# A change to a kernel

A Trainium2 kernel in raw Bass for eight cores. Each change is traced through the code before it is run; then its result is given, and at the end why.

## The inputs

From the reference program:

~~~python
kernel_name = 'mk_recurrent_d1_jaxref_1024_2a0748'
def setup_inputs(seed: int = 0):
    np.random.seed(seed)
    _w = jnp.asarray
    def _L0_attn_setup():
        import math
        import jax, jax.numpy as jnp
        import numpy as np
        NUM_HEADS = 8
        ATTN_STD = np.array([1.0, 2.0, 4.0, 8.0, 1.0, 2.0, 4.0, 8.0], dtype=np.float32)
        ATTN_OFFSET = np.array([-1.0, -2.0, -4.0, -8.0, -1.0, -2.0, -4.0, -8.0], dtype=np.float32)
        def _gaussian_attn_weights(qlen, dtype):
            stds = jnp.asarray(ATTN_STD, dtype=dtype)[:, None, None]
            offs = jnp.asarray(ATTN_OFFSET, dtype=dtype)[:, None, None]
            q = jnp.arange(qlen, dtype=dtype)[None, :, None]
            k = jnp.arange(qlen, dtype=dtype)[None, None, :]
            dist = k - q - offs
            inv_norm = 1.0 / (stds * math.sqrt(2.0 * math.pi))
            return inv_norm * jnp.exp(-0.5 * (dist / stds) ** 2)
        key = jax.random.key(seed)
        k1, k2, k3 = jax.random.split(key, 3)
        B, L, D = (2, 2048, 1024)
        values = jax.random.normal(k1, (B, L, D), dtype=jnp.float32)
        input_weights = 0.02 * jax.random.normal(k2, (D, D), dtype=jnp.float32)
        output_weight = 0.02 * jax.random.normal(k3, (D, D), dtype=jnp.float32)
        return {'values': values, 'input_weights': input_weights, 'output_weight': output_weight}
    _L0_attn_in = _L0_attn_setup()
    def _L0_ffn_setup():
        import jax, jax.numpy as jnp
        import numpy as np
        NUM_EXPERTS = 8
        HIDDEN = 1024
        FFN = 4096
        BATCH = 2
        SEQ = 2048
        key = jax.random.key(seed)
        k_x, k_g, k_u, k_d = jax.random.split(key, 4)
        scale_in = 1.0 / np.sqrt(HIDDEN)
        scale_mid = 1.0 / np.sqrt(FFN)
        return {'hidden_states': jax.random.normal(k_x, (BATCH, SEQ, HIDDEN), dtype=jnp.float32), 'Wg': jax.random.normal(k_g, (NUM_EXPERTS, HIDDEN, FFN), dtype=jnp.float32) * scale_in, 'Wu': jax.random.normal(k_u, (NUM_EXPERTS, HIDDEN, FFN), dtype=jnp.float32) * scale_in, 'Wd': jax.random.normal(k_d, (NUM_EXPERTS, FFN, HIDDEN), dtype=jnp.float32) * scale_mid}
    _L0_ffn_in = _L0_ffn_setup()
    _d = {
        "L0_attn_values": _L0_attn_in["values"],
        "L0_attn_input_weights": _L0_attn_in["input_weights"],
        "L0_attn_output_weight": _L0_attn_in["output_weight"],
        "L0_ffn_Wg": _L0_ffn_in["Wg"],
        "L0_ffn_Wu": _L0_ffn_in["Wu"],
        "L0_ffn_Wd": _L0_ffn_in["Wd"],
    }
    _x0 = _d["L0_attn_values"]
    _d["L0_attn_values"] = jax.random.normal(jax.random.fold_in(jax.random.key(seed), 1), (2, 8192, 1024), dtype=_x0.dtype)
    del _x0
    return _d
~~~

## The kernel

This version passes the check below.

~~~python
import numpy as np
from contextlib import ExitStack
import concourse.bass as bass
import concourse.mybir as mybir
from concourse.bass_utils import run_bass_kernel_spmd
F32 = mybir.dt.float32
F16 = mybir.dt.float16
BF16 = mybir.dt.bfloat16
I32 = mybir.dt.int32
AF = mybir.ActivationFunctionType
ALU = mybir.AluOpType
D = 1024
JC = 8
F = 4096
E = 8
R = 2048
HALO = 128
NT = (R + 2 * HALO) // 128
NM = R // 128
QB = 4
NH = 8
NS = 4
LO = [14, 28, 54, 108]
HI = [144, 160, 190, 252]
PW = [LO[s] + HI[s] for s in range(NS)]
PO = [sum(PW[:s]) for s in range(NS)]
A11, A12, A22, S1, S2, S3, S4 = range(7)
B11, B21, B22, T3, T1, T2, T4 = range(7)
PRODUCTS = [("a", A11, B11, True), ("c", S3, T3, True), ("a", S2, T2, False), ("b", A12, B21, True),
            ("a", S1, T1, False), ("c", A22, T4, False), ("a", S4, B22, False)]
GPC = 4
NP = 2
NG = E * F // 256
NQ = NG // GPC
LAST = NP * NG + 2 * NP * NQ - 1
NGU = 4
NHS = GPC + 1
UNITS = []
for _c in range(NP * NQ):
    UNITS.append(("U", _c // NQ, _c % NQ, 0))
    if _c:
        UNITS += [("D", (_c - 1) // NQ, (_c - 1) % NQ, _j) for _j in range(2)]
    UNITS += [("U", _c // NQ, _c % NQ, _g) for _g in range(1, GPC)]
UNITS += [("D", NP - 1, NQ - 1, _j) for _j in range(2)]
AT = {_u: _k for _k, _u in enumerate(UNITS)}
N_U, N_AF, N_PL = [0], [0], [0]
for _u in UNITS:
    N_U.append(N_U[-1] + (_u[0] == "U"))
    N_AF.append(N_AF[-1] + (1 if _u[0] == "U" else 2))
    N_PL.append(N_PL[-1] + (3 if _u[0] == "U" else 6))
FINALS = []
_k = AT["D", 0, NQ - 1, 1]
for _f, (_after, _who) in enumerate([(_k, "V"), (_k, "V"), (_k + 1, "V"), (_k + 1, "G"),
                                     (_k + 2, "G"), (_k + 3, "G"), (_k + 4, "V"), (_k + 4, "G")]):
    FINALS.append((0, 2 * (_f // 4) + _f % 2 + 4 * (_f % 4 // 2), AT["D", 0, NQ - 1, _f // 4], _after, _who))
_k = AT["D", NP - 1, NQ - 1, 1]
for _f, _who in enumerate(["VG", "VG", "VG", "VG", "VG", "VP", "VP", "VP"]):
    FINALS.append((1, 2 * (_f // 4) + _f % 2 + 4 * (_f % 4 // 2), AT["D", 1, NQ - 1, _f // 4], _k, _who))
F1 = 8
STORED = [0, 1, 2, 3, 4, 5, 6, 7, 8, 9, 10, 13, 11, 14, 12, 15]
N_FV = [2 * sum("V" in t[4] for t in FINALS[:_f + 1]) for _f in range(16)]
N_FG = [2 * sum("G" in t[4] for t in FINALS[:_f + 1]) for _f in range(16)]
V_ORDER = [("T", 0), ("T", 1), ("V", 0, 0, 0), ("T", 2), ("V", 1, 0, 0), ("T", 3), ("V", 2, 0, 0), ("V", 3, 0, 0)]
V_ORDER += [("V", _i, 0, 1) for _i in range(4)] + [("T", 4)] + [("V", _i, 1, None) for _i in range(4)]
V_ORDER += [("T", 5)]
for _i in range(4, NT):
    V_ORDER.append(("V", _i, 0, None))
    if _i + 2 < NT:
        V_ORDER.append(("T", _i + 2))
    V_ORDER.append(("V", _i, 1, None))
class Mem:
    pass
def group(unit):
    return unit[1] * NG + unit[2] * GPC + unit[3]
def chunk(unit):
    return unit[1] * NQ + unit[2]
def finals_after(k, who):
    return [f for f, t in enumerate(FINALS) if t[3] == k and who in t[4]]
def att_cols(qb, h, kt):
    s = h % NS
    k0 = 128 * kt - 512 * qb
    a, b = max(0, k0 - LO[s]), min(512, k0 + HI[s])
    return a, b, PO[s] + a - (k0 - LO[s])
def pool_program(nc, m):
    g = nc.gpsimd
    g.memset(m.ident[:, :], 0.0).then_inc(m.s_const, 1)
    g.wait_ge(m.s_const, 1)
    g.affine_select(out=m.ident[:, :], in_=m.ident[:, :], compare_op=ALU.not_equal, fill=1.0, base=0,
                    pattern=[[-1, 128]], channel_multiplier=1).then_inc(m.s_const, 1)
    g.memset(m.eps_c[:, :], 1e-5).then_inc(m.s_const, 1)
    for iq in range(4):
        g.dma_start(m.wiT[:, iq, :, :], m.wi_h[iq]).then_inc(m.s_wi[iq], 16)
    g.iota(m.io_i[:, :], pattern=[[-1, PW[3]]], base=LO[3], channel_multiplier=1).then_inc(m.s_io, 1)
    g.wait_ge(m.s_io, 1)
    g.tensor_copy(m.io_f[:, :], m.io_i[:, :]).then_inc(m.s_io, 1)
    g.wait_ge(m.s_xn, 10)
    g.dma_start(m.woT[:, :, :], m.wo_h[:, :, :]).then_inc(m.s_wo, 16)
    def load_gu(n):
        g.dma_start(m.gu_raw(n), m.wgu_h[n % NG]).then_inc(m.s_gu[n % NGU], 16)
    def load_wd(n):
        for r in (T3, B11, B22, B21):
            g.dma_start(m.wd(r), m.wd_h[n % NQ, r]).then_inc(m.s_wd[r], 16)
    g.wait_ge(m.s_xn, NT)
    g.wait_ge(m.s_tp, NT)
    load_gu(0)
    load_gu(1)
    g.wait_ge(m.s_v, 2 * NT)
    load_wd(0)
    g.wait_ge(m.s_s, NM)
    load_gu(2)
    load_gu(3)
    def final_sums(f):
        ps, t, _, _, who = FINALS[f]
        g.wait_ge(m.s_fl[m.place(f)], 32 * m.uses(f))
        for dh in range(2):
            cols = slice(512 * dh, 512 * (dh + 1))
            y = m.g_sb[:, t, cols]
            if who == "G":
                g.wait_ge(m.s_fs, 2 * f + dh + 1)
                g.tensor_tensor(y, y, m.sf(f)[:, cols], op=ALU.mult).then_inc(m.s_fx[1], 1)
                g.wait_ge(m.s_fx[1], 2 * sum(u[4] == "G" for u in FINALS[:f]) + dh + 1)
            else:
                g.wait_ge(m.s_fv, N_FV[f] - 1 + dh)
            g.tensor_tensor(y, y, m.xf(f)[:, cols], op=ALU.add).then_inc(m.s_fg, 1)
    for k, unit in enumerate(UNITS):
        if k == LAST:
            final_sums(F1)
        if unit[0] == "U":
            n = group(unit)
            if n == 2:
                for b in range(4):
                    g.wait_ge(m.s_sst[b], 16 * (NM // 4))
            for i, (blk, tg, tu) in enumerate(((A11, 0, 1), (A22, 2, 3), (S3, 4, 5))):
                g.wait_ge(m.s_sl, 4 * N_U[k] + i + 1)
                g.wait_ge(m.s_c, 6 * k + 2 * i + 2)
                g.tensor_tensor(m.H(blk, n), m.tmp[:, tg, :], m.tmp[:, tu, :], op=ALU.mult).then_inc(m.s_pl, 1)
            if n + NGU < NP * NG:
                g.wait_ge(m.s_pr, 14 * (k + 1))
                load_gu(n + NGU)
        else:
            first = unit[2] == 0
            if first and unit[1]:
                for b in range(2):
                    g.wait_ge(m.s_out[b], 16 * (2 * unit[3] + 2))
            for i, (th, dh) in enumerate(((0, 0), (1, 1), (1, 0))):
                for x in range(2):
                    y = m.g_sb[:, 4 * th + 2 * unit[3] + x, 512 * dh:512 * (dh + 1)]
                    g.wait_ge(m.s_c, 6 * k + 2 * i + x + 1)
                    if first:
                        g.tensor_copy(y, m.tmp[:, 2 * i + x, :]).then_inc(m.s_pl, 1)
                    else:
                        g.tensor_tensor(y, y, m.tmp[:, 2 * i + x, :], op=ALU.add).then_inc(m.s_pl, 1)
            if unit[3] == 1 and chunk(unit) + 1 < NP * NQ:
                g.wait_ge(m.s_pr, 14 * (k + 1))
                load_wd(chunk(unit) + 1)
        for f in finals_after(k, "G"):
            if f != F1:
                final_sums(f)
def sync_program(nc, m):
    s = nc.sync
    for i in range(NT):
        if i >= 4:
            s.wait_ge(m.s_xn, i - 3)
        s.dma_start(m.x_t[:, i % 4, :], m.x_h[128 * i:128 * (i + 1), :]).then_inc(m.s_x[i % 4], 16)
    for t in range(NM):
        s.wait_ge(m.s_se, t + 1)
        s.dma_start(m.s_h[128 * t:128 * (t + 1), :], m.s_st(t)).then_inc(m.s_sst[t % 4], 16)
    def load(f):
        r0 = 1024 * FINALS[f][0] + 128 * FINALS[f][1]
        s.dma_start(m.sf(f), m.s_h[r0:r0 + 128, :]).then_inc(m.s_fl[m.place(f)], 16)
        s.dma_start(m.xf(f), m.x_h[HALO + r0:HALO + r0 + 128, :]).then_inc(m.s_fl[m.place(f)], 16)
    def store(f):
        ps, t, _, _, who = FINALS[f]
        r0 = 1024 * ps + 128 * t
        if "G" in who:
            s.wait_ge(m.s_fg, N_FG[f])
        else:
            s.wait_ge(m.s_fv, N_FV[f])
        s.dma_start(m.out_h[r0:r0 + 128, :], m.g_sb[:, t, :]).then_inc(m.s_out[f % 2], 16)
    for b in range(4):
        s.wait_ge(m.s_sst[b], 16 * (NM // 4))
    s.wait_ge(m.s_pr, 14 * (AT["U", 0, NQ - 1, GPC - 1] + 1))
    load(0)
    load(1)
    for f in range(F1):
        store(f)
        load(f + 2)
    for f in range(F1 + 2, 16):
        s.wait_ge(m.s_pr, 14 * (AT["U", NP - 1, NQ - 1, min(f - F1 - 2, GPC - 1)] + 1))
        load(f)
    for f in STORED[F1:]:
        store(f)
    for b in range(2):
        s.wait_ge(m.s_out[b], 16 * 8)
def act_program(nc, m):
    a = nc.scalar
    def tables():
        a.wait_ge(m.s_io, 2)
        for s in range(NS):
            std = float(2 ** s)
            inv_norm = 1.0 / (std * np.sqrt(2.0 * np.pi))
            o = LO[3] - LO[s]
            if s:
                a.wait_ge(m.s_pt, 3 * s)
            a.activation(m.ptmp[:, 0:PW[s]], m.io_f[:, o:o + PW[s]], AF.Square,
                         bias=1.0, scale=1.0 / std).then_inc(m.s_pt, 1)
            a.wait_ge(m.s_pt, 3 * s + 1)
            a.activation(m.ptmp[:, 0:PW[s]], m.ptmp[:, 0:PW[s]], AF.Exp, scale=-0.5).then_inc(m.s_pt, 1)
            a.wait_ge(m.s_pt, 3 * s + 2)
            a.mul(m.ptab[:, PO[s]:PO[s] + PW[s]], m.ptmp[:, 0:PW[s]], inv_norm).then_inc(m.s_pt, 1)
    def sqrt(i):
        if i == 0:
            a.wait_ge(m.s_const, 3)
        a.wait_ge(m.s_ag, i + 1)
        a.activation(m.st(i)[:, 2:3], m.st(i)[:, 1:2], AF.Sqrt,
                     bias=m.eps_c[:, 0:1], scale=1.0).then_inc(m.s_sq, 1)
    n_sq, v = 0, 0
    for item in V_ORDER:
        if item == ("T", 8):
            tables()
        if item[0] == "T":
            i = item[1]
            while n_sq < min(NT, i + 3):
                sqrt(n_sq)
                n_sq += 1
            a.wait_ge(m.s_tp, i + 1)
            a.activation(m.xT_tile(i), m.bank_16(6 + i % 2).rearrange("p (a f) -> p a f", a=JC),
                         AF.Copy).then_inc(m.s_xT, 1)
        elif item[3] != 0:
            _, i, ih, _ = item
            a.wait_ge(m.s_v, v + 1)
            a.activation(m.vtok(i)[:, 512 * ih:512 * (ih + 1)], m.bank(v % 4), AF.Copy).then_inc(m.s_vt, 1)
            v += 1
    for b in range(0, NH * QB, 2):
        h, qb = b % NH, b // NH
        a.wait_ge(m.s_at, b + 1)
        a.activation(m.attT[:, h, 512 * qb:512 * (qb + 1)], m.bank(b % 4), AF.Copy).then_inc(m.s_ae[0], 1)
    for t in range(NM):
        a.wait_ge(m.s_s, t + 1)
        if t >= 4:
            a.wait_ge(m.s_sst[t % 4], 16 * (t // 4))
        a.activation(m.s_st(t), m.bank(4 + 2 * (t % 2), 1024), AF.Copy).then_inc(m.s_se, 1)
    def final_silu(f, dh):
        ps, t, k, _, who = FINALS[f]
        x, i = t % 2, [[0, None], [2, 1]][t // 4][dh]
        if i is None:
            a.wait_ge(m.s_af, N_AF[k] + x + 1)
        else:
            a.wait_ge(m.s_pl, N_PL[k] + 2 * i + x + 1)
        y = m.g_sb[:, t, 512 * dh:512 * (dh + 1)]
        if f < F1:
            a.activation(y, y, AF.Silu).then_inc(m.s_fs, 1)
            return
        q = 2 * (f - F1) + dh
        if 2 <= q < 4:
            a.wait_ge(m.s_c, 6 * LAST + 2)
        elif 4 <= q < 6:
            a.wait_ge(m.s_c, 6 * LAST + 6)
        elif q >= 6:
            a.wait_ge(m.s_fv, N_FV[F1 - 1] + q - 5)
        a.activation(m.fb(q), y, AF.Silu).then_inc(m.s_fs, 1)
    for k, unit in enumerate(UNITS):
        for i, bank in enumerate((m.a, m.c, m.a)):
            for x in range(2):
                if k:
                    step = i + 1 if UNITS[k - 1][0] == "U" else 2 * i + x + 1
                    a.wait_ge(m.s_pl, N_PL[k - 1] + step)
                    if 2 * i + x == 2 and UNITS[k - 1][0] == "U":
                        a.wait_ge(m.s_af, N_AF[k])
                a.wait_ge(m.s_pr, 14 * k + 2 * i + x + 1)
                a.activation(m.tmp[:, 2 * i + x, :], bank(k, x), AF.Copy).then_inc(m.s_sn, 1)
            if k == LAST and i == 1:
                a.wait_ge(m.s_af, N_AF[k])
                final_silu(F1, 0)
                final_silu(F1, 1)
        if unit[0] == "U":
            for i in range(3):
                a.wait_ge(m.s_c, 6 * k + 2 * i + 1)
                a.activation(m.tmp[:, 2 * i, :], m.tmp[:, 2 * i, :], AF.Silu).then_inc(m.s_sl, 1)
            a.wait_ge(m.s_pr, 14 * k + 13)
            a.wait_ge(m.s_pl, N_PL[k] + 2)
            a.activation(m.tmp[:, 2, :], m.a(k, 0), AF.Silu).then_inc(m.s_sl, 1)
        for f, t in enumerate(FINALS):
            if t[3] == k and f != F1:
                final_silu(f, 0)
                final_silu(f, 1)
def dve_program(nc, m):
    v = nc.vector
    def stats(i):
        v.wait_ge(m.s_x[i % 4], 16 * (i // 4 + 1))
        v.bn_stats(m.st(i)[:, 4:10], m.x_t[:, i % 4, 0:512]).then_inc(m.s_bn, 1)
        v.bn_stats(m.st(i)[:, 10:16], m.x_t[:, i % 4, 512:1024]).then_inc(m.s_bn, 1)
        v.wait_ge(m.s_bn, 2 * i + 2)
        v.bn_aggr(m.st(i)[:, 0:2], m.st(i)[:, 4:16]).then_inc(m.s_ag, 1)
    stats(0)
    for i in range(NT):
        if i + 1 < NT:
            stats(i + 1)
        v.wait_ge(m.s_sq, i + 1)
        v.reciprocal(m.st(i)[:, 3:4], m.st(i)[:, 2:3]).then_inc(m.s_rc, 1)
        v.wait_ge(m.s_rc, i + 1)
        if i >= 2:
            v.wait_ge(m.s_tp, i - 1)
        v.tensor_scalar(m.xn_b[:, i % 2, :], m.x_t[:, i % 4, :], m.st(i)[:, 0:1], m.st(i)[:, 3:4],
                        op0=ALU.subtract, op1=ALU.mult).then_inc(m.s_xn, 1)
    for b in range(1, NH * QB, 2):
        h, qb = b % NH, b // NH
        v.wait_ge(m.s_at, b + 1)
        v.tensor_copy(m.attT[:, h, 512 * qb:512 * (qb + 1)], m.bank(b % 4)).then_inc(m.s_ae[1], 1)
    def x_sum(r, ps):
        a21 = m.xT[:, ps, 0:4, 512:1024]
        if r == S1:
            v.tensor_tensor(m.X(S1, ps), a21, m.X(A22, ps), op=ALU.add).then_inc(m.s_xs, 1)
        elif r == S3:
            v.wait_ge(m.s_xs, 4 * ps + 1)
            v.tensor_tensor(m.X(S3, ps), m.X(A11, ps), a21, op=ALU.subtract).then_inc(m.s_xs, 1)
        elif r == S2:
            v.wait_ge(m.s_xs, 4 * ps + 1)
            v.tensor_tensor(m.X(S2, ps), m.X(S1, ps), m.X(A11, ps), op=ALU.subtract).then_inc(m.s_xs, 1)
        else:
            v.wait_ge(m.s_xs, 4 * ps + 3)
            v.tensor_tensor(m.X(S4, ps), m.X(A12, ps), m.X(S2, ps), op=ALU.subtract).then_inc(m.s_xs, 1)
    def gu_sums(n):
        w = lambda r: m.gu_sb[:, n % NGU, 1024 * r:1024 * (r + 1)]
        v.wait_ge(m.s_gu[n % NGU], 16 * (n // NGU + 1))
        v.tensor_tensor(w(T1), w(T3), w(B11), op=ALU.subtract).then_inc(m.s_cg, 1)
        v.wait_ge(m.s_cg, 4 * n + 1)
        v.tensor_tensor(w(T3), w(B22), w(T3), op=ALU.subtract).then_inc(m.s_cg, 1)
        v.tensor_tensor(w(T2), w(B22), w(T1), op=ALU.subtract).then_inc(m.s_cg, 1)
        v.wait_ge(m.s_cg, 4 * n + 3)
        v.tensor_tensor(w(T4), w(B21), w(T2), op=ALU.subtract).then_inc(m.s_cg, 1)
    def wd_sums(n, half):
        if half == 0:
            for r in (T3, B11, B22, B21):
                v.wait_ge(m.s_wd[r], 16 * (n + 1))
            v.tensor_tensor(m.wd(T1), m.wd(T3), m.wd(B11), op=ALU.subtract).then_inc(m.s_cw, 1)
            v.wait_ge(m.s_cw, 4 * n + 1)
            v.tensor_tensor(m.wd(T3), m.wd(B22), m.wd(T3), op=ALU.subtract).then_inc(m.s_cw, 1)
        else:
            v.tensor_tensor(m.wd(T2), m.wd(B22), m.wd(T1), op=ALU.subtract).then_inc(m.s_cw, 1)
            v.wait_ge(m.s_cw, 4 * n + 3)
            v.tensor_tensor(m.wd(T4), m.wd(B21), m.wd(T2), op=ALU.subtract).then_inc(m.s_cw, 1)
    v.wait_ge(m.s_at, NH * QB)
    for r in (S1, S3, S2, S4):
        x_sum(r, 0)
    gu_sums(0)
    gu_sums(1)
    def final_sums(f):
        ps, t, _, _, who = FINALS[f]
        v.wait_ge(m.s_fl[m.place(f)], 32 * m.uses(f))
        col = [slice(0, 512), slice(512, 1024)]
        y = [m.g_sb[:, t, c] for c in col]
        g = y if f < F1 else [m.fb(2 * (f - F1) + dh) for dh in range(2)]
        n = 2 * sum(u[4] in ("V", "VP") for u in FINALS[:f])
        for dh in range(2):
            v.wait_ge(m.s_fs, 2 * f + dh + 1)
            if who == "VG":
                v.tensor_tensor(y[dh], g[dh], m.sf(f)[:, col[dh]], op=ALU.mult).then_inc(m.s_fv, 1)
            else:
                v.tensor_tensor(g[dh], g[dh], m.sf(f)[:, col[dh]], op=ALU.mult).then_inc(m.s_fx[0], 1)
        if who != "VG":
            for dh in range(2):
                v.wait_ge(m.s_fx[0], n + dh + 1)
                v.tensor_tensor(y[dh], g[dh], m.xf(f)[:, col[dh]], op=ALU.add).then_inc(m.s_fv, 1)
    for k, unit in enumerate(UNITS):
        if k == LAST:
            final_sums(F1)
        turn = unit == ("U", 0, NQ - 1, GPC - 1)
        for i, bank in enumerate((m.b, m.a, m.c)):
            for x in range(2):
                t = m.tmp[:, 2 * i + x, :]
                v.wait_ge(m.s_sn, 6 * k + 2 * i + x + 1)
                v.wait_ge(m.s_pr, 14 * k + 7 + 2 * i + x)
                v.tensor_tensor(t, t, bank(k, x), op=ALU.add).then_inc(m.s_c, 1)
            if turn:
                v.wait_ge(m.s_pr, 14 * k + 10)
                x_sum((S1, S3, S2)[i], 1)
        if turn:
            v.wait_ge(m.s_pr, 14 * (k + 1))
            x_sum(S4, 1)
        if unit[0] == "U":
            n = group(unit)
            if n == 2:
                for b in range(4):
                    v.wait_ge(m.s_sst[b], 16 * (NM // 4))
            nu = N_U[k]
            if k > LAST - 3 and unit[3] >= 2:
                wd_sums(chunk(unit), unit[3] - 2)
            v.wait_ge(m.s_sl, 4 * nu + 4)
            v.wait_ge(m.s_pr, 14 * k + 14)
            v.tensor_tensor(m.H(A12, n), m.tmp[:, 2, :], m.a(k, 1), op=ALU.mult).then_inc(m.s_af, 1)
            v.wait_ge(m.s_pl, N_PL[k] + 3)
            v.tensor_tensor(m.H(S1, n), m.H(S3, n), m.H(A22, n), op=ALU.add).then_inc(m.s_hc, 1)
            v.wait_ge(m.s_hc, 4 * nu + 1)
            v.tensor_tensor(m.H(S3, n), m.H(A11, n), m.H(S3, n), op=ALU.subtract).then_inc(m.s_hc, 1)
            v.tensor_tensor(m.H(S2, n), m.H(S1, n), m.H(A11, n), op=ALU.subtract).then_inc(m.s_hc, 1)
            v.wait_ge(m.s_hc, 4 * nu + 3)
            v.wait_ge(m.s_af, N_AF[k + 1])
            v.tensor_tensor(m.H(S4, n), m.H(A12, n), m.H(S2, n), op=ALU.subtract).then_inc(m.s_hc, 1)
            if n + 2 < NP * NG:
                gu_sums(n + 2)
            if unit[3] >= 2 and k <= LAST - 3:
                wd_sums(chunk(unit), unit[3] - 2)
        else:
            if unit[2] == 0 and unit[1]:
                for b in range(2):
                    v.wait_ge(m.s_out[b], 16 * (2 * unit[3] + 2))
            for x in range(2):
                y = m.g_sb[:, 2 * unit[3] + x, 512:1024]
                v.wait_ge(m.s_pr, 14 * k + 13 + x)
                if unit[2] == 0:
                    v.tensor_copy(y, m.a(k, x)).then_inc(m.s_af, 1)
                else:
                    v.tensor_tensor(y, y, m.a(k, x), op=ALU.add).then_inc(m.s_af, 1)
        for f in finals_after(k, "V"):
            if f != F1:
                final_sums(f)
def pe_program(nc, m):
    p = nc.tensor
    nv = 0
    for item in V_ORDER:
        if item[0] == "T":
            i = item[1]
            if i == 0:
                p.wait_ge(m.s_const, 2)
            p.wait_ge(m.s_xn, i + 1)
            if i >= 2:
                p.wait_ge(m.s_xT, i - 1)
            tb = m.bank_16(6 + i % 2)
            for jc in range(JC):
                inst = p.transpose(tb[:, 128 * jc:128 * (jc + 1)],
                                   m.xn_b[:, i % 2, 128 * jc:128 * (jc + 1)], m.ident[:, :])
            inst.then_inc(m.s_tp, 1)
        else:
            _, i, ih, part = item
            p.wait_ge(m.s_xT, i + 1)
            for iq in (2 * ih, 2 * ih + 1):
                if part in (None, iq - 2 * ih):
                    p.wait_ge(m.s_wi[iq], 16)
            b = i % 4 if part is not None else nv % 4
            if nv >= 4 and part is None:
                p.wait_ge(m.s_vt, nv - 3)
            out = m.bank(b).rearrange("p (q f) -> p q f", q=2)
            for jc in range(JC):
                if part is None:
                    inst = p.matmul(out, m.xT_tile(i)[:, jc, :], m.wiT[:, 2 * ih:2 * ih + 2, jc, :],
                                    start=(jc == 0), stop=(jc == JC - 1))
                else:
                    inst = p.matmul(out[:, part, :], m.xT_tile(i)[:, jc, :], m.wiT[:, 2 * ih + part, jc, :],
                                    start=(jc == 0), stop=(jc == JC - 1), skip_group_check=True)
            if part != 0:
                inst.then_inc(m.s_v, 1)
                nv += 1
    p.wait_ge(m.s_vt, 2 * NT)
    p.wait_ge(m.s_pt, 3 * NS)
    for b in range(NH * QB):
        h, qb = b % NH, b // NH
        if b >= 4:
            p.wait_ge(m.s_ae[b % 2], (b - 4) // 2 + 1)
        kts = range(4 * qb - 1, 4 * qb + 5)
        for kt in kts:
            c0, c1, o = att_cols(qb, h, kt)
            inst = p.matmul(m.bank(b % 4)[:, c0:c1], m.vtok(kt + 1)[:, 128 * h:128 * (h + 1)],
                            m.ptab[:, o:o + c1 - c0], start=(kt == kts[0]), stop=(kt == kts[-1]),
                            skip_group_check=True)
        inst.then_inc(m.s_at, 1)
    p.wait_ge(m.s_wo, 16)
    for t in range(NM):
        if t % 4 == 0:
            p.wait_ge(m.s_ae[0], 4 * (t // 4 + 1))
            p.wait_ge(m.s_ae[1], 4 * (t // 4 + 1))
        if t >= 2:
            p.wait_ge(m.s_se, t - 1)
        for ih in range(2):
            for jc in range(JC):
                inst = p.matmul(m.bank(4 + 2 * (t % 2) + ih), m.attT[:, jc, 128 * t:128 * (t + 1)],
                                m.woT[:, jc, 512 * ih:512 * (ih + 1)],
                                start=(jc == 0), stop=(jc == JC - 1))
        inst.then_inc(m.s_s, 1)
    p.wait_ge(m.s_se, NM)
    for k, unit in enumerate(UNITS):
        if unit[0] == "U":
            p.wait_ge(m.s_cg, 4 * (group(unit) + 1))
        else:
            p.wait_ge(m.s_cw, 4 * (chunk(unit) + 1))
            u = AT["U", unit[1], unit[2], GPC - 1]
        for i, (where, ra, rb, start) in enumerate(PRODUCTS):
            for x in range(2):
                if unit[0] == "U" and ra >= S1:
                    p.wait_ge(m.s_xs, 4 * unit[1] + {S1: 1, S3: 2, S2: 3, S4: 4}[ra])
                elif unit[0] == "D" and ra >= S1:
                    p.wait_ge(m.s_hc, 4 * N_U[u] + {S1: 1, S3: 2, S2: 3, S4: 4}[ra])
                elif unit[0] == "D" and ra == A12:
                    p.wait_ge(m.s_af, N_AF[u + 1])
                elif unit[0] == "D":
                    p.wait_ge(m.s_pl, N_PL[u] + {A11: 1, A22: 2}[ra])
                if i == 0 and k >= 2:
                    if UNITS[k - 2][0] == "D":
                        p.wait_ge(m.s_af, N_AF[k - 2] + x + 1)
                    elif x == 0:
                        p.wait_ge(m.s_sl, 4 * N_U[k - 2] + 4)
                    else:
                        p.wait_ge(m.s_af, N_AF[k - 1])
                elif i == 1 and k:
                    p.wait_ge(m.s_c, 6 * (k - 1) + 5 + x)
                elif i == 2:
                    p.wait_ge(m.s_sn, 6 * k + 1 + x)
                elif i == 3 and k:
                    p.wait_ge(m.s_c, 6 * (k - 1) + 1 + x)
                elif i == 4:
                    p.wait_ge(m.s_sn, 6 * k + 5 + x)
                elif i == 5:
                    p.wait_ge(m.s_sn, 6 * k + 3 + x)
                elif i == 6:
                    p.wait_ge(m.s_c, 6 * k + 3 + x)
                out = (m.a if where == "a" else m.b if where == "b" else m.c)(k, x)
                for kt in range(4):
                    if unit[0] == "U":
                        n = group(unit)
                        lhs = m.gu(n, rb, x, kt)
                        rhs = m.X(ra, unit[1])[:, kt, :]
                    else:
                        j = 2 * unit[3] + x
                        lhs = m.H(ra, GPC * chunk(unit) + kt)[:, 128 * j:128 * (j + 1)]
                        rhs = m.wd(rb)[:, 512 * kt:512 * (kt + 1)]
                    inst = p.matmul(out, lhs, rhs, start=(start and kt == 0), stop=(kt == 3),
                                    skip_group_check=True)
                inst.then_inc(m.s_pr, 1)
def build_program():
    nc = bass.Bass("TRN2", target_bir_lowering=False)
    m = Mem()
    m.x_h = nc.dram_tensor("x", [NT * 128, D], F32, kind="ExternalInput")
    m.wi_h = nc.dram_tensor("wiT", [4, 128, JC, 256], F32, kind="ExternalInput")
    m.wo_h = nc.dram_tensor("woT", [128, JC, D], F32, kind="ExternalInput")
    m.wgu_h = nc.dram_tensor("wgu", [NG, 128, 4 * 1024], F32, kind="ExternalInput")
    m.wd_h = nc.dram_tensor("wd", [NQ, 4, 128, 2048], F32, kind="ExternalInput")
    m.out_h = nc.dram_tensor("out", [R, D], F32, kind="ExternalOutput")
    m.s_h = nc.dram_tensor("s_spill", [R, D], F32, kind="Internal")
    with ExitStack() as es:
        def sbuf(name, shape, dt):
            return es.enter_context(nc.sbuf_tensor(name, shape, dt))
        def sem(name):
            return es.enter_context(nc.semaphore(name))
        m.xT = sbuf("xnT", [128, NP, JC, 1024], F16)
        xs = sbuf("x_sums", [128, 3, 4, 512], F16)
        x_at = {S1: 0, S2: 1, S4: 2}
        def x_op(r, ps):
            if r in x_at:
                return xs[:, x_at[r], :, :]
            k0 = 4 if r in (A12, A22) else 0
            c0 = 0 if r in (A11, A12) else 512
            return m.xT[:, ps, k0:k0 + 4, c0:c0 + 512]
        m.X = x_op
        m.g_sb = sbuf("g_sb", [128, 8, D], F32)
        h_sb = sbuf("h_sb", [128, NHS, 7, 512], BF16)
        m.H = lambda r, n: h_sb[:, n % NHS, r, :]
        wd_sb = sbuf("wd_sb", [128, 7, 2048], BF16)
        m.wd = lambda r: wd_sb[:, r, :]
        m.gu_sb = sbuf("gu_sb", [128, NGU, 7 * 1024], BF16)
        m.gu_raw = lambda n: m.gu_sb[:, n % NGU, 0:4096]
        m.gu = lambda n, r, x, kt: m.gu_sb[:, n % NGU, 1024 * r + 512 * x + 128 * kt:
                                           1024 * r + 512 * x + 128 * kt + 128]
        m.tmp = sbuf("tmp", [128, 6, 512], F32)
        stat = sbuf("stat", [128, 4, 16], F32)
        m.st = lambda i: stat[:, i % 4, :]
        m.ident = sbuf("ident", [128, 128], F16)
        m.eps_c = sbuf("eps_c", [128, 1], F32)
        m.attT = m.g_sb[:, :, :].rearrange("p a b -> p (a b)").bitcast(BF16).rearrange("p (a f) -> p a f", a=JC)
        h_flat = h_sb[:, :, :, :].rearrange("p a b c -> p (a b c)")
        wd_flat = wd_sb[:, :, :].rearrange("p a b -> p (a b)")
        m.wiT = wd_flat[:, 0:8192].rearrange("p (q a f) -> p q a f", q=4, a=JC)
        m.vtok = lambda i: h_flat[:, D * i:D * (i + 1)] if i < 15 else wd_flat[:, 8192 + D * (i - 15):8192 + D * (i - 14)]
        s_st = h_flat[:, 7168:15360].bitcast(F32)
        m.s_st = lambda t: s_st[:, D * (t % 4):D * (t % 4) + D]
        gu_flat = m.gu_sb[:, :, :].rearrange("p a b -> p (a b)")
        m.x_t = gu_flat[:, 0:8192].bitcast(F32).rearrange("p (a f) -> p a f", a=4)
        m.xn_b = gu_flat[:, 8192:10240].bitcast(F16).rearrange("p (a f) -> p a f", a=2)
        m.woT = gu_flat[:, 14336:22528].rearrange("p (a f) -> p a f", a=JC)
        xs_flat = xs[:, :, :, :].rearrange("p a b c -> p (a b c)")
        xTh = xs_flat[:, 0:2048].rearrange("p (a b c) -> p a b c", a=2, b=JC)
        m.ptab = xs_flat[:, 2048:2048 + sum(PW)].bitcast(BF16)
        pt_w = xs_flat[:, 3072:3072 + 6 * PW[3]].bitcast(F32)
        m.io_f, m.ptmp = pt_w[:, 0:PW[3]], pt_w[:, PW[3]:2 * PW[3]]
        m.io_i = pt_w[:, 2 * PW[3]:3 * PW[3]].bitcast(I32)
        m.xT_tile = lambda i: (m.xT[:, (i - 1) // 8, :, 128 * ((i - 1) % 8):128 * ((i - 1) % 8) + 128]
                               if 0 < i < NT - 1 else xTh[:, 0 if i == 0 else 1, :, :])
        fin = m.xT[:, :, :, :].rearrange("p s a b -> p (s a b)").bitcast(F32)
        def final_place(f):
            if f < F1 + 2:
                return f % 2
            return {10: 4, 11: 5, 12: 6, 13: 7, 14: 2, 15: 3}[f]
        def final_at(f, xs01):
            pl = final_place(f)
            if pl < 4:
                return fin[:, 2048 * pl + D * xs01:2048 * pl + D * xs01 + D]
            slot = (NP * NG + pl - 4 - GPC) % NGU
            return m.gu_sb[:, slot, 2048 * xs01:2048 * xs01 + 2048].bitcast(F32)
        m.place = final_place
        m.uses = lambda f: f // 2 + 1 if f < F1 + 2 else 1
        m.sf = lambda f: final_at(f, 0)
        m.xf = lambda f: final_at(f, 1)
        psum = es.enter_context(nc.psum_tensor("psum", [128, 4096], F32))
        psum_16 = psum[:, :].bitcast(F16)
        m.bank = lambda i, w=512: psum[:, 512 * i:512 * i + w]
        m.bank_16 = lambda i: psum_16[:, 1024 * i:1024 * (i + 1)]
        m.a = lambda k, x: m.bank(2 * (k % 2) + x)
        m.b = lambda k, x: m.bank(4 + x)
        m.c = lambda k, x: m.bank(6 + x)
        m.fb = lambda q: m.bank([2 * ((LAST + 1) % 2), 2 * ((LAST + 1) % 2) + 1, 4, 5, 6, 7][q % 6])
        m.s_const, m.s_io, m.s_pt = sem("s_const"), sem("s_io"), sem("s_pt")
        m.s_x = [sem(f"s_x{i}") for i in range(4)]
        m.s_bn, m.s_ag, m.s_sq, m.s_rc = sem("s_bn"), sem("s_ag"), sem("s_sq"), sem("s_rc")
        m.s_xn, m.s_tp, m.s_xT = sem("s_xn"), sem("s_tp"), sem("s_xT")
        m.s_wi, m.s_wo = [sem(f"s_wi{i}") for i in range(4)], sem("s_wo")
        m.s_v, m.s_vt = sem("s_v"), sem("s_vt")
        m.s_at, m.s_ae = sem("s_at"), [sem("s_ae0"), sem("s_ae1")]
        m.s_s, m.s_se = sem("s_s"), sem("s_se")
        m.s_sst = [sem(f"s_sst{i}") for i in range(4)]
        m.s_gu = [sem(f"s_gu{i}") for i in range(NGU)]
        m.s_wd = [sem(f"s_wd{i}") for i in range(4)]
        m.s_xs, m.s_cg, m.s_cw = sem("s_xs"), sem("s_cg"), sem("s_cw")
        m.s_pr = sem("s_pr")
        m.s_sn, m.s_c = sem("s_sn"), sem("s_c")
        m.s_sl, m.s_pl = sem("s_sl"), sem("s_pl")
        m.s_af, m.s_hc = sem("s_af"), sem("s_hc")
        m.s_fs, m.s_fx = sem("s_fs"), [sem("s_fx0"), sem("s_fx1")]
        m.s_fv, m.s_fg = sem("s_fv"), sem("s_fg")
        m.s_fl = [sem(f"s_fl{i}") for i in range(8)]
        m.s_out = [sem("s_out0"), sem("s_out1")]
        pool_program(nc, m)
        sync_program(nc, m)
        act_program(nc, m)
        dve_program(nc, m)
        pe_program(nc, m)
    nc.finalize()
    return nc
def kernel(L0_attn_values, L0_attn_input_weights, L0_attn_output_weight,
           L0_ffn_Wg, L0_ffn_Wu, L0_ffn_Wd):
    x = np.asarray(L0_attn_values, dtype=np.float32)
    wi = np.asarray(L0_attn_input_weights, dtype=np.float32)
    wo = np.asarray(L0_attn_output_weight, dtype=np.float32)
    wg = np.asarray(L0_ffn_Wg, dtype=np.float32)
    wu = np.asarray(L0_ffn_Wu, dtype=np.float32)
    wd = np.asarray(L0_ffn_Wd, dtype=np.float32)
    B, L, _ = x.shape
    wiT = np.ascontiguousarray(wi.T.reshape(JC, 128, 4, 256).transpose(2, 1, 0, 3))
    woT = np.ascontiguousarray(wo.T.reshape(JC, 128, D).transpose(1, 0, 2))
    wgu = np.empty((E, 16, 128, 4, 2, 4, 128), dtype=np.float32)
    for x01, w in enumerate((wg, wu)):
        w7 = w.reshape(E, 2, 4, 128, 16, 2, 128)
        for r, (rh, ch) in enumerate(((0, 0), (1, 0), (1, 1), (0, 1))):
            wgu[:, :, :, r, x01] = w7[:, rh, :, :, :, ch, :].transpose(0, 3, 2, 1, 4)
    wdp = np.empty((E, 4, 4, 128, 4, 512), dtype=np.float32)
    w7 = wd.reshape(E, 4, 4, 2, 128, 2, 512)
    for r, (rh, ch) in enumerate(((0, 0), (1, 0), (1, 1), (0, 1))):
        wdp[:, :, r] = w7[:, :, :, rh, :, ch, :].transpose(0, 1, 3, 2, 4)
    nc = build_program()
    in_maps = []
    for c in range(8):
        b, s0 = c // 4, (c % 4) * R
        xp = np.zeros((NT * 128, D), dtype=np.float32)
        lo, hi = max(0, s0 - HALO), min(L, s0 + R + HALO)
        xp[lo - (s0 - HALO):hi - (s0 - HALO)] = x[b, lo:hi]
        in_maps.append({"x": xp, "wiT": wiT, "woT": woT, "wgu": wgu.reshape(NG, 128, 4096),
                        "wd": wdp.reshape(NQ, 4, 128, 2048)})
    res = run_bass_kernel_spmd(nc, in_maps, core_ids=list(range(8)))
    out = np.empty((B, L, D), dtype=np.float32)
    for c in range(8):
        b, s0 = c // 4, (c % 4) * R
        out[b, s0:s0 + R] = res.results[c]["out"]
    return out
~~~

## The check

Each version is built for the chip and then run in the instruction-level simulator with its race detector on. The run must end, and the outputs must be finite and agree with the reference within bounds. A version can fail by a data race, a semaphore race, a deadlock, NaN or inf, wrong values, a read of memory that it has not written, or a refusal by the build. The simulator fills memory that was never written with NaN and refuses most reads of bytes that still belong to an earlier tile. The race detector takes semaphore waits and drains, with what follows from them, as order. Queue order serves between TensorE's matmuls and transposes, except in the row-tile case below; on another engine it does not order a compute instruction's write after an earlier compute instruction's read, whatever the distance. It also counts as data races, when nothing orders them, two engines on one PSUM bank and 32-partition quadrant, reads included; two matmuls from different row tiles of one tiling mode into one bank and quadrant; and two Pool instructions in which different Q7 cores both read or both write the same 16 partitions, the cores being counted from each operand's start partition. A wait on an engine's compute instruction covers its earlier compute instructions. Most reads of SBUF or PSUM bytes last written under another tensor's name are refused, padding included.

## Change 1, to the kernel above

~~~diff
--- before.py
+++ after.py
@@ -50,14 +50,14 @@
     N_PL.append(N_PL[-1] + (3 if _u[0] == "U" else 6))
 FINALS = []
 _k = AT["D", 0, NQ - 1, 1]
-for _f, (_after, _who) in enumerate([(_k, "V"), (_k, "V"), (_k + 1, "V"), (_k + 1, "G"),
-                                     (_k + 2, "G"), (_k + 3, "G"), (_k + 4, "V"), (_k + 4, "G")]):
-    FINALS.append((0, 2 * (_f // 4) + _f % 2 + 4 * (_f % 4 // 2), AT["D", 0, NQ - 1, _f // 4], _after, _who))
+for _f, (_after, _who, _send) in enumerate([(_k, "V", _k + 1), (_k, "V", _k + 1), (_k + 1, "V", _k + 2),
+                                            (_k + 1, "G", _k + 1), (_k + 2, "G", _k + 2), (_k + 3, "G", _k + 3),
+                                            (_k + 4, "G", _k + 4), (_k + 4, "V", _k + 4)]):
+    FINALS.append((0, 2 * (_f // 4) + _f % 2 + 4 * (_f % 4 // 2), AT["D", 0, NQ - 1, _f // 4], _after, _who, _send))
 _k = AT["D", NP - 1, NQ - 1, 1]
-for _f, _who in enumerate(["VG", "VG", "VG", "VG", "VG", "VP", "VP", "VP"]):
-    FINALS.append((1, 2 * (_f // 4) + _f % 2 + 4 * (_f % 4 // 2), AT["D", 1, NQ - 1, _f // 4], _k, _who))
+for _f in range(8):
+    FINALS.append((1, 2 * (_f // 4) + _f % 2 + 4 * (_f % 4 // 2), AT["D", 1, NQ - 1, _f // 4], _k, "V", _k))
 F1 = 8
-STORED = [0, 1, 2, 3, 4, 5, 6, 7, 8, 9, 10, 13, 11, 14, 12, 15]
 N_FV = [2 * sum("V" in t[4] for t in FINALS[:_f + 1]) for _f in range(16)]
 N_FG = [2 * sum("G" in t[4] for t in FINALS[:_f + 1]) for _f in range(16)]
 V_ORDER = [("T", 0), ("T", 1), ("V", 0, 0, 0), ("T", 2), ("V", 1, 0, 0), ("T", 3), ("V", 2, 0, 0), ("V", 3, 0, 0)]
@@ -75,7 +75,7 @@
 def chunk(unit):
     return unit[1] * NQ + unit[2]
 def finals_after(k, who):
-    return [f for f, t in enumerate(FINALS) if t[3] == k and who in t[4]]
+    return [f for f, t in enumerate(FINALS) if t[3] == k and t[4] == who]
 def att_cols(qb, h, kt):
     s = h % NS
     k0 = 128 * kt - 512 * qb
@@ -109,22 +109,27 @@
     g.wait_ge(m.s_s, NM)
     load_gu(2)
     load_gu(3)
-    def final_sums(f):
-        ps, t, _, _, who = FINALS[f]
-        g.wait_ge(m.s_fl[m.place(f)], 32 * m.uses(f))
+    def final_products(f):
+        ps, t, _, _, who, _ = FINALS[f]
+        g.wait_ge(m.s_fl[m.place(f)], 16 * m.uses(f))
         for dh in range(2):
             cols = slice(512 * dh, 512 * (dh + 1))
             y = m.g_sb[:, t, cols]
-            if who == "G":
-                g.wait_ge(m.s_fs, 2 * f + dh + 1)
-                g.tensor_tensor(y, y, m.sf(f)[:, cols], op=ALU.mult).then_inc(m.s_fx[1], 1)
-                g.wait_ge(m.s_fx[1], 2 * sum(u[4] == "G" for u in FINALS[:f]) + dh + 1)
-            else:
-                g.wait_ge(m.s_fv, N_FV[f] - 1 + dh)
-            g.tensor_tensor(y, y, m.xf(f)[:, cols], op=ALU.add).then_inc(m.s_fg, 1)
+            g.wait_ge(m.s_fs, 2 * f + dh + 1)
+            g.tensor_tensor(y, y, m.sf(f)[:, cols], op=ALU.mult).then_inc(m.s_fg, 1)
+    def send(f):
+        ps, t, _, _, who, _ = FINALS[f]
+        r0 = 1024 * ps + 128 * t
+        if f == 0:
+            g.wait_ge(m.s_pre, 16)
+        if who == "G":
+            g.wait_ge(m.s_fg, N_FG[f])
+        else:
+            g.wait_ge(m.s_fv, N_FV[f])
+        g.dma_start(m.out_h[r0:r0 + 128, :], m.g_sb[:, t, :], accum_op=ALU.add).then_inc(m.s_out[f % 2], 16)
     for k, unit in enumerate(UNITS):
         if k == LAST:
-            final_sums(F1)
+            send(F1)
         if unit[0] == "U":
             n = group(unit)
             if n == 2:
@@ -154,8 +159,10 @@
                 g.wait_ge(m.s_pr, 14 * (k + 1))
                 load_wd(chunk(unit) + 1)
         for f in finals_after(k, "G"):
-            if f != F1:
-                final_sums(f)
+            final_products(f)
+        for f, t in enumerate(FINALS):
+            if t[5] == k and f != F1:
+                send(f)
 def sync_program(nc, m):
     s = nc.sync
     for i in range(NT):
@@ -165,31 +172,19 @@
     for t in range(NM):
         s.wait_ge(m.s_se, t + 1)
         s.dma_start(m.s_h[128 * t:128 * (t + 1), :], m.s_st(t)).then_inc(m.s_sst[t % 4], 16)
-    def load(f):
-        r0 = 1024 * FINALS[f][0] + 128 * FINALS[f][1]
-        s.dma_start(m.sf(f), m.s_h[r0:r0 + 128, :]).then_inc(m.s_fl[m.place(f)], 16)
-        s.dma_start(m.xf(f), m.x_h[HALO + r0:HALO + r0 + 128, :]).then_inc(m.s_fl[m.place(f)], 16)
-    def store(f):
-        ps, t, _, _, who = FINALS[f]
-        r0 = 1024 * ps + 128 * t
-        if "G" in who:
-            s.wait_ge(m.s_fg, N_FG[f])
-        else:
-            s.wait_ge(m.s_fv, N_FV[f])
-        s.dma_start(m.out_h[r0:r0 + 128, :], m.g_sb[:, t, :]).then_inc(m.s_out[f % 2], 16)
     for b in range(4):
         s.wait_ge(m.s_sst[b], 16 * (NM // 4))
-    s.wait_ge(m.s_pr, 14 * (AT["U", 0, NQ - 1, GPC - 1] + 1))
-    load(0)
-    load(1)
-    for f in range(F1):
-        store(f)
-        load(f + 2)
-    for f in range(F1 + 2, 16):
-        s.wait_ge(m.s_pr, 14 * (AT["U", NP - 1, NQ - 1, min(f - F1 - 2, GPC - 1)] + 1))
-        load(f)
-    for f in STORED[F1:]:
-        store(f)
+    s.wait_ge(m.s_pr, 14 * 8)
+    s.dma_start(m.out_h[:, :], m.x_h[HALO:HALO + R, :]).then_inc(m.s_pre, 16)
+    for f in range(16):
+        r0 = 1024 * FINALS[f][0] + 128 * FINALS[f][1]
+        if f == 0:
+            s.wait_ge(m.s_pr, 14 * (AT["U", 0, NQ - 1, GPC - 1] + 1))
+        elif 2 <= f < F1 + 2:
+            s.wait_ge(m.s_out[f % 2], 16 * (f // 2))
+        elif f >= F1 + 2:
+            s.wait_ge(m.s_pr, 14 * (AT["U", NP - 1, NQ - 1, min(f - F1 - 2, GPC - 1)] + 1))
+        s.dma_start(m.sf(f), m.s_h[r0:r0 + 128, :]).then_inc(m.s_fl[m.place(f)], 16)
     for b in range(2):
         s.wait_ge(m.s_out[b], 16 * 8)
 def act_program(nc, m):
@@ -241,7 +236,7 @@
             a.wait_ge(m.s_sst[t % 4], 16 * (t // 4))
         a.activation(m.s_st(t), m.bank(4 + 2 * (t % 2), 1024), AF.Copy).then_inc(m.s_se, 1)
     def final_silu(f, dh):
-        ps, t, k, _, who = FINALS[f]
+        ps, t, k, _, who, _ = FINALS[f]
         x, i = t % 2, [[0, None], [2, 1]][t // 4][dh]
         if i is None:
             a.wait_ge(m.s_af, N_AF[k] + x + 1)
@@ -345,26 +340,18 @@
         x_sum(r, 0)
     gu_sums(0)
     gu_sums(1)
-    def final_sums(f):
-        ps, t, _, _, who = FINALS[f]
-        v.wait_ge(m.s_fl[m.place(f)], 32 * m.uses(f))
-        col = [slice(0, 512), slice(512, 1024)]
-        y = [m.g_sb[:, t, c] for c in col]
-        g = y if f < F1 else [m.fb(2 * (f - F1) + dh) for dh in range(2)]
-        n = 2 * sum(u[4] in ("V", "VP") for u in FINALS[:f])
+    def final_products(f):
+        ps, t, _, _, who, _ = FINALS[f]
+        v.wait_ge(m.s_fl[m.place(f)], 16 * m.uses(f))
         for dh in range(2):
+            cols = slice(512 * dh, 512 * (dh + 1))
+            y = m.g_sb[:, t, cols]
+            g = y if f < F1 else m.fb(2 * (f - F1) + dh)
             v.wait_ge(m.s_fs, 2 * f + dh + 1)
-            if who == "VG":
-                v.tensor_tensor(y[dh], g[dh], m.sf(f)[:, col[dh]], op=ALU.mult).then_inc(m.s_fv, 1)
-            else:
-                v.tensor_tensor(g[dh], g[dh], m.sf(f)[:, col[dh]], op=ALU.mult).then_inc(m.s_fx[0], 1)
-        if who != "VG":
-            for dh in range(2):
-                v.wait_ge(m.s_fx[0], n + dh + 1)
-                v.tensor_tensor(y[dh], g[dh], m.xf(f)[:, col[dh]], op=ALU.add).then_inc(m.s_fv, 1)
+            v.tensor_tensor(y, g, m.sf(f)[:, cols], op=ALU.mult).then_inc(m.s_fv, 1)
     for k, unit in enumerate(UNITS):
         if k == LAST:
-            final_sums(F1)
+            final_products(F1)
         turn = unit == ("U", 0, NQ - 1, GPC - 1)
         for i, bank in enumerate((m.b, m.a, m.c)):
             for x in range(2):
@@ -414,7 +401,7 @@
                     v.tensor_tensor(y, y, m.a(k, x), op=ALU.add).then_inc(m.s_af, 1)
         for f in finals_after(k, "V"):
             if f != F1:
-                final_sums(f)
+                final_products(f)
 def pe_program(nc, m):
     p = nc.tensor
     nv = 0
@@ -598,7 +585,6 @@
         m.place = final_place
         m.uses = lambda f: f // 2 + 1 if f < F1 + 2 else 1
         m.sf = lambda f: final_at(f, 0)
-        m.xf = lambda f: final_at(f, 1)
         psum = es.enter_context(nc.psum_tensor("psum", [128, 4096], F32))
         psum_16 = psum[:, :].bitcast(F16)
         m.bank = lambda i, w=512: psum[:, 512 * i:512 * i + w]
@@ -623,8 +609,7 @@
         m.s_sn, m.s_c = sem("s_sn"), sem("s_c")
         m.s_sl, m.s_pl = sem("s_sl"), sem("s_pl")
         m.s_af, m.s_hc = sem("s_af"), sem("s_hc")
-        m.s_fs, m.s_fx = sem("s_fs"), [sem("s_fx0"), sem("s_fx1")]
-        m.s_fv, m.s_fg = sem("s_fv"), sem("s_fg")
+        m.s_fs, m.s_fv, m.s_fg, m.s_pre = sem("s_fs"), sem("s_fv"), sem("s_fg"), sem("s_pre")
         m.s_fl = [sem(f"s_fl{i}") for i in range(8)]
         m.s_out = [sem("s_out0"), sem("s_out1")]
         pool_program(nc, m)
~~~

### Trace

1. The diff, in order.
- FINALS: pass-0 entries gain a sixth field, the unit after which Pool sends the tile. Owners of f=6 and f=7 become "G" and "V". All pass-1 entries become "V". STORED goes.
- `finals_after`: equality on the owner in place of membership.
- Pool: `final_sums` becomes `final_products` (multiply only, `s_fg`), and a new `send(f)` does an accumulating DMA of `g_sb` into `out_h`, incrementing `s_out[f % 2]`. Sends, except `send(F1)` at the start of unit LAST, run at the end of a unit, after the products.
- Sync: stores and `xf` loads go. A DRAM-to-DRAM prefill of `out` with `x` increments `s_pre`. One `sf` load per f remains, on `s_fl[place]`, with waits on `s_out` for f=2..9.
- ACT: only the tuple unpacking.
- DVE: `final_products`, multiply only, into `g_sb`, `s_fv`.
- Setup: `m.xf` and `s_fx` go, `s_pre` comes.

2. Positions. NG = 8*4096/256 = 128, NQ = 32, LAST = 256+128-1 = 383. Chunk 0 has 4 units (0..3), each later chunk 6. Chunk 31 starts at 4+30*6 = 184: U184, D185, D186, U187, U188, U189. So the load gate for f=0, `AT["U", 0, NQ - 1, GPC - 1]`, is 189. Chunk 32 starts at 190: U190, D191, D192, U193, U194, U195; then U196 and D197. So `_k` = 192.
Pass-0 entries as (after, owner, send): f0 (192,V,193), f1 (192,V,193), f2 (193,V,194), f3 (193,G,193), f4 (194,G,194), f5 (195,G,195), f6 (196,G,196), f7 (196,V,196).

3. Is the new accumulating DMA legal? It goes from SBUF to DRAM on the GpSimd queue. The Trainium skill's DMA page ties per-element accumulate to SWDGE, that is, GpSimd, and both sides are F32, so there is no cast. The same page warns that an accumulate beside another access of the same bytes loses data unless the earlier DMA's semaphore is waited on. `if f == 0: g.wait_ge(m.s_pre, 16)` stands on Pool before every later send, since f=0 is sent first, and 16 is the full count of the single prefill. Each output tile is accumulated once, in disjoint rows. Closed.

4. Does the prefill read or overwrite anything live? It reads `x_h` rows 128..2175, an input that only loads read, and writes all of `out_h`, which nothing else touches before the sends. No SBUF is involved. Its descriptors are long rows, far below 65,535 per engine. Closed.

5. Counts on `s_fl`. `place(f)` = f%2 for f<10 and `uses` = f//2+1, now with one DMA of 16 per load, so 16*uses is exact: f=0 waits `s_fl[0]` >= 16, f=3 waits `s_fl[1]` >= 32, f=9 waits `s_fl[1]` >= 80. For f>=10 each place is its own semaphore with one increment. Can two loads on one place be in flight together? Load f=2 follows `s.wait_ge(m.s_out[f % 2], 16 * (f // 2))`, so send 0, hence product 0, hence load 0, has ended. The counts are consistent.

6. Who releases each load? Sync loads in the order 0, 1, 2, 3, ...
- f=0 after `s_pr` >= 14*190; f=1 at once after it.
- f=2 waits `s_out[0]` >= 16: send(0).
- f=3 waits `s_out[1]` >= 16: send(1).
- f=4 waits `s_out[0]` >= 32: send(2).
- f=5 waits `s_out[1]` >= 32: send(3).
- f=9 waits `s_out[1]` >= 64: send(7).
Before the change the slot was released by a store on the sync queue itself; now it is released by Pool. The question becomes whether Pool can always reach a send before it needs the load that the send releases.

7. Pool at unit 192: `finals_after(192, "G")` is empty, since f0 and f1 are "V". No entry has a sixth field of 192. Pool issues no send. DVE at 192 runs products 0 and 1: `s_fl[0]` and `s_fl[1]` reach 16 and `s_fs` is raised by ACT's `final_silu`, so `s_fv` reaches 4. Fine so far, and `s_out` is still 0 on both.

8. Pool at unit 193, a U unit: it does three multiplies and `load_gu`, whose wait 14*194 on `s_pr` needs only the unit's own matmuls. Then comes
`for f in finals_after(k, "G"): final_products(f)`
before
`for f, t in enumerate(FINALS): if t[5] == k and f != F1: send(f)`.
`finals_after(193, "G")` is [3]. `final_products(3)` starts with `g.wait_ge(m.s_fl[m.place(f)], 16 * m.uses(f))` = `s_fl[1]` >= 32.
`s_fl[1]` holds 16 from load 1. The other 16 comes from load 3, which waits for `s_out[1]` >= 16. The only increments of `s_out[1]` are sends of odd f; the first is send(1), with sixth field 193, in the loop behind `final_products(3)` on the same Pool queue.

9. Can another path break that circle? `s_out` is incremented nowhere but in `send`, which only Pool runs. Send(0) also stands behind the blocked wait, so sync does not even get past load 2, and load 3 queues behind it. `place` puts no f>=10 on place 1 (10..15 map to 4, 5, 6, 7, 2, 3), and those loads come later on sync anyway. Pool's queue is in order, so the wait holds everything behind it. The cycle is Pool (`s_fl[1]` >= 32) -> sync load 3 (and load 2) -> `s_out` -> Pool's sends 1 and 0. It holds on every schedule.

10. What else stalls: DVE's product 2 at 193 waits on load 2 and also stops. ACT and TensorE can run on only until they need DVE's or Pool's next increments, so the whole core halts without end.

11. Remaining places, briefly. Had the sends come first, unit 194 would ask for product 4 (load 4, released by send(2)) ahead of send(2) at 194, the same fault again. In pass 1, `send(F1)` at LAST waits `s_fv` for product 8, which DVE runs at the start of LAST; nothing circular there. The sixth field of f=9..15 is 192+192-1 = 383, so their sends follow LAST's Pool work.

12. Does any fault precede unit 193? Load 0 and load 1 write `fin` columns 0..1023 and 2048..3071, inside pass 0's half of `xT` (columns 0..4095), after `s_pr` >= 14*190, which covers pass 0's last U matmuls; pass-0 x sums on DVE were finished before those. `x_sum(…, 1)` at the turn reads the other half. Products 0 and 1 on DVE and the silu on ACT are ordered by `s_fs`. No earlier race or wrong count appears.

13. Forecast. The memory accesses that come before unit 193 look ordered. The first fault is certain: at unit 193 Pool waits for the load of tile 3 in front of the send of tile 1 that must free that load's slot. The run should stop in a deadlock there.

Verdict before the run: it deadlocks (chance of passing: 2 in 100).

### Result

The version deadlocked.

~~~text
DeadlockException: Deadlock detected!
simulate(): machine quiescent with 5 timeline(s) still parked — deadlock:
  Core 0: SP waits for PL, PL waits for SP.
  Core 0: SP is stuck at I-4863 (EventSemaphore, just before kernel.py:187): s_out0 (Sem160) is 0 and must be >= 16. PL I-2439 (DMACopy, kernel.py:129) would add 16, but comes 7 instructions after I-2432, where PL is stuck; 7 more instructions would add to it.
  Core 0: PL is stuck at I-2432 (EventSemaphore, just before kernel.py:119): s_fl1 (Sem153) is 16 and must be >= 32. SP I-4866 (DMACopy, kernel.py:187) would add 16, but comes 3 instructions after I-4863, where SP is stuck; 3 more instructions would add to it.
  Core 0: ACT is stuck at I-9958 (EventSemaphore, just before kernel.py:274): s_c (Sem143) is 1164 and must be >= 1165. DVE I-21355 (TensorTensor, kernel.py:361) would add 1, but comes 7 instructions after I-21348, where DVE is stuck; 1139 more instructions would add to it.
  Core 0: DVE is stuck at I-21348 (EventSemaphore, just before kernel.py:351): s_fl0 (Sem152) is 16 and must be >= 32. SP I-4864 (DMACopy, kernel.py:187) would add 16, but comes 1 instruction after I-4863, where SP is stuck; 3 more instructions would add to it.
  Core 0: PE is stuck at I-44567 (EventSemaphore, just before kernel.py:513): s_c (Sem143) is 1164 and must be >= 1167. DVE I-21355 (TensorTensor, kernel.py:361) would add 1, but comes 7 instructions after I-21348, where DVE is stuck; 1139 more instructions would add to it.
~~~

## Trying a fix

Steps 8 and 9 found this. PL's `s_fl1` at 16, needing 32, is product 3's wait; SP's `s_out0` at 0, needing 16, gates load 2 ahead of load 3. Sends 0 and 1 must precede product 3, and, by step 11, send 2 must precede product 4.

~~~diff
--- before.py
+++ after.py
@@ -159,7 +159,7 @@
                 g.wait_ge(m.s_pr, 14 * (k + 1))
                 load_wd(chunk(unit) + 1)
-        for f in finals_after(k, "G"):
-            final_products(f)
         for f, t in enumerate(FINALS):
+            if f in finals_after(k, "G"):
+                final_products(f)
             if t[5] == k and f != F1:
                 send(f)
~~~

Pool now runs send 0, send 1, product 3, send 3 at unit 193 and send 2, product 4, send 4 at 194, so each load's releasing send precedes its product. Units 195 and 196 need only earlier sends or DVE's product 7. Counts per semaphore are unchanged, and each later send follows a load that waited for the send two before it. The main risk is the accumulating DMA, which has not yet executed. Chance of passing: 88 in 100.

The patched version passed the check.

The pass confirms that merging the two Pool loops in tile order cures the deadlock, and that the accumulating sends work in the check; the patched version was not run on a chip. The sends stay on Pool, and the added order is needed. The forecast's "each later send follows a load that waited for the send two before it" holds for sends 2 to 9 only: loads 10 to 15 wait on `s_pr`.

## Why change 1 failed

On an in-order queue, the operation that frees a slot must stand before any wait for that slot's refill. The rule comes from the code and the message; the hang page of the Trainium skill lists an unsatisfiable set of semaphore waits as a cause of hangs. Before the change the sync queue ran `store(f)` and then `load(f + 2)`, and the wait in `store(f)` for the tile's sums was what let the load go, so Pool never held a release behind a wait for the load that the release lets through. A chip would hang on these waits as well; not run.

The trace in hindsight. Steps 8 and 9 decided it. Step 11's claim that sends first would bring the same fault at 194 is false: "the same fault again" assumes that product 4 precedes `send(2)`, but with sends first `send(2)` precedes it. The step missed what would stop the send loop if it were moved whole ahead of the products: `send(3)` also has sixth field 193 and waits `s_fg` >= `N_FG[3]` = 2, which product 3, then behind it on Pool, would have to give. Pool would stall at 193 for another reason. The patched version's merged loop runs sends 0 and 1, then product 3, then `send(3)`. Its pass bears out step 12, which found no race before unit 193, and steps 3 to 5 on the accumulating DMA, the prefill and the counts on `s_fl`.

To carry over. When a slot's release moves onto a queue that also waits for that slot's next load, list that queue's instructions in order: the release of a slot must precede any wait for its refill, and any wait for another load that is issued behind that refill, as load 3 is behind load 2.
